# A change to a kernel

A Trainium2 kernel in raw Bass. Each change is traced through the code before it is run; then its result is given, and at the end why.

## The inputs

From the reference program:

~~~python
kernel_name = 'mk_cond_resid_d1_seqx_r2_6301cc'
_drawn_inputs = setup_inputs
def setup_inputs(seed: int=0):
    np.random.seed(seed)
    _w = jnp.asarray
    def _rec_inputs():
        import jax
        import jax.numpy as jnp
        _rk = jax.random.key(seed)
        x = -0.0002928 + 1 * jax.random.normal(jax.random.fold_in(_rk, 1), (8, 512, 512), jnp.float32)
        _lenS = 512 - jax.random.randint(jax.random.fold_in(_rk, 7), (8,), 0, max(1, 512 // 4) + 1, jnp.int32)
        _lenS2 = 512 - jax.random.randint(jax.random.fold_in(_rk, 8), (8,), 0, max(1, 512 // 4) + 1, jnp.int32)
        cond_1024 = 0.0061147 + 1.02565 * jax.random.normal(jax.random.fold_in(_rk, 11), (8, 512), jnp.float32)
        return (x, cond_1024)
    x, cond_1024 = _rec_inputs()
    def _L0_cond_setup():
        import jax, jax.numpy as jnp
        import numpy as np
        D_MODEL = 512
        NUM_HEADS = 16
        HEAD_DIM = D_MODEL // NUM_HEADS
        def _split_heads(t):
            B, S, _ = t.shape
            return t.reshape(B, S, NUM_HEADS, HEAD_DIM).transpose(0, 2, 1, 3)
        key = jax.random.key(seed)
        ks = jax.random.split(key, 8)
        B, S = (4, 512)
        scale = 1.0 / np.sqrt(D_MODEL)
        return {'x': jax.random.normal(ks[0], (B, S, D_MODEL), jnp.float32), 'tokens': jax.random.normal(ks[1], (B, 1, D_MODEL), jnp.float32), 'Wq': jax.random.normal(ks[2], (D_MODEL, D_MODEL), jnp.float32) * scale, 'bq': jnp.zeros((D_MODEL,), jnp.float32), 'Wk': jax.random.normal(ks[3], (D_MODEL, D_MODEL), jnp.float32) * scale, 'bk': jnp.zeros((D_MODEL,), jnp.float32), 'Wv': jax.random.normal(ks[4], (D_MODEL, D_MODEL), jnp.float32) * scale, 'bv': jnp.zeros((D_MODEL,), jnp.float32)}
    _L0_cond_all = _L0_cond_setup()
    _L0_cond_in = {k: v for k, v in _L0_cond_all.items() if k in ('Wq', 'bq', 'Wk', 'bk', 'Wv', 'bv')}
    del _L0_cond_all
    return {'x': x, 'cond_1024': cond_1024, 'L0_cond_Wq': _L0_cond_in['Wq'], 'L0_cond_bq': _L0_cond_in['bq'], 'L0_cond_Wk': _L0_cond_in['Wk'], 'L0_cond_bk': _L0_cond_in['bk'], 'L0_cond_Wv': _L0_cond_in['Wv'], 'L0_cond_bv': _L0_cond_in['bv']}
def setup_inputs(seed=0):
    import zlib
    import numpy as np
    out = dict(_drawn_inputs(seed))
    spreads = {'L0_cond_bq': (0.0, 0.38), 'L0_cond_bk': (0.0, 0.8), 'L0_cond_bv': (0.0, 0.1)}
    factors = {}
    for name, (base, spread) in spreads.items():
        noise = np.random.default_rng([zlib.crc32(name.encode()), seed]).standard_normal(out[name].shape)
        drawn = base * np.exp(spread * noise) if base else spread * noise
        out[name] = jnp.asarray(drawn.astype(out[name].dtype))
    for name, factor in factors.items():
        out[name] = (out[name] * factor).astype(out[name].dtype)
    return out
~~~

## The kernel

This version passes the check below. Parts that the changes do not touch are left out, as marked.

~~~python
from contextlib import ExitStack
import concourse.bass as bass
from concourse import mybir
F32 = mybir.dt.float32
F32R = mybir.dt.float32r
ALU = mybir.AluOpType
ACT = mybir.ActivationFunctionType
AXX = mybir.AxisListType.X
P = 128
B, S, D = 8, 512, 512
H, HD = 16, 32
KC = D // P
G = B * KC
NSLOT = 3
NB = 2
SLOTS = 16
SCALE = float(HD) ** -0.5
FIN = 4
WARM = 3
MAX_LEAD = 9
PROJ = (0, 1, 3, 3, 3, 3, 3, 3, 3, 3, 3, 3, 2, 1, 1, 1)
VALUES_AT = 1
TURN_AT = 9
V_AT, X_AT, Q_HI_AT, K_HI_AT = 4, 5, 10, 16
Q_LO_AT, K_LO_AT = 11, 17
FINISH_AT = (1, 1, 1, 1)
SUMS_AT = (4, 6)
END_Q_HI_AT, END_Q_LO_AT, END_K_HI_AT, END_K_LO_AT, END_V_AT = 4, 5, 10, 11, 16
END_MAXIMA = ((1, 1, 1, 1, 1, 1, 1, 1, 1, 1, 1, 1, 1, 1, 1, 1), (1, 1, 1, 1, 1, 1, 1, 0, 0, 0, 0, 0, 0, 0, 0, 0))
END_VALUES_AT = ((5, 11), (4, 10), (3, 9))
END_TOTALS_AT = ((2, 15), (3, 3), (3, 12))
END_SUMS_AT = 13
LAST_EARLY_AT = 12
END_KEY_SUMS_AT = 504
def cond_attention(nc, xT, condT, wqT, wkT, wvT, biasT, outT):
    with ExitStack() as ctx:
        def sb(name, shape, dt=F32):
            return ctx.enter_context(nc.sbuf_tensor(name, shape, dt))
        def sem(name):
            return ctx.enter_context(nc.semaphore(name))
        Qs = sb("Qs", [P, NSLOT, 4, S], F32R)
        Ks = sb("Ks", [P, NSLOT, 4, S], F32R)
        Pt = sb("Pt", [P, KC, 4, S])
        A = sb("A", [P, 4, S])
        room = nc.sbuf_base
        sb("weights", [P, 6, KC, D])
        Wh = nc.alloc_sbuf_tensor_at("Wh", [P, 3, KC, D], F32R, offset=room)
        Wl = nc.alloc_sbuf_tensor_at("Wl", [P, 3, KC, D], F32R, offset=room + 4 * 3 * KC * D)
        Pt2 = nc.alloc_sbuf_tensor_at("Pt2", [P, KC, 4, S], F32, offset=room)
        A2 = nc.alloc_sbuf_tensor_at("A2", [P, 4, S], F32, offset=room + 4 * KC * 4 * S)
        ends = nc.alloc_sbuf_tensor_at("ends", [P, 4, S], F32, offset=room + 4 * (KC + 1) * 4 * S)
        Xh = sb("Xh", [P, 2, KC, S], F32R)
        Xl = sb("Xl", [P, 2, KC, S], F32R)
        V = sb("V", [P, 2, KC, D])
        xr = sb("xr", [P, 2, S])
        hi = sb("hi", [P, 2, S], F32R)
        lo = sb("lo", [P, 2, S], F32R)
# ... lines 58 to 60 left out
        rc = sb("rc", [P, 16])
        mf = sb("mf", [P, 2, 16])
        mx = sb("mx", [P, 2, 32], F32R)
        mt = sb("mt", [P, 2, 32])
        ones = sb("ones", [P, HD])
# ... lines 66 to 71 left out
        bank = [ctx.enter_context(nc.psum_tensor(f"bank{i}", [P, 512], F32)) for i in range(8)]
        MXB = bank[0:2]
        STB = bank[2:4]
        OB = bank[4:6]
        RB = bank[6:8]
# ... lines 77 to 96 left out
        a_wv = sem("a_wv")
# ... lines 98 to 106 left out
        v_lo = sem("v_lo")
        v_mx = sem("v_mx")
        v_mt = sem("v_mt")
        v_s = sem("v_s")
        v_f = sem("v_f")
        v_mh = sem("v_mh")
        v_ml = sem("v_ml")
        t_tc = sem("t_tc")
        t_tb = sem("t_tb")
        t_pj = sem("t_pj")
        t_vj = sem("t_vj")
        t_mx = sem("t_mx")
        t_st = sem("t_st")
        t_pv = sem("t_pv")
        t_l = sem("t_l")
        wdram = [wqT, wkT, wvT]
        wraw = [Pt[:, i, :, :] for i in range(3)]
        xraw = Pt[:, 3, :, :]
        part = [rr, ot]
        RANGES = ((0, 1), (1, 2), (2, 4))
        turns = {}
        def ring_bank(use):
            return RB[turns[use] % NB]
        def freed(use):
            kind, g = use
            return {"q": (v_lo, 2 * g + 1), "k": (v_lo, 2 * g + 2), "v": (a_v, g + 1)}[kind]
        def v_bank():
            return ring_bank(("v", G - 1))
        def k_bank():
            return ring_bank(("k", G - 1))
        THREE = SLOTS * (G - 3) + 4
        def st_bank(u):
            return (STB + [v_bank()])[(u - THREE) % 3] if u >= THREE else STB[u % 2]
        def o_bank(g):
            return {G - 3: k_bank(), G - 2: OB[1], G - 1: OB[0]}[g] if g >= G - 3 else OB[g % 2]
        def stacked(qk, g):
            return (Xh, Xl)[qk][:, 0, :, :] if g == G - 1 else (Qs, Ks)[qk][:, g % NSLOT, :, :]
        def exponentials(g):
            return Pt2 if g in (G - 3, G - 1) else Pt
        def added_up(g):
            return {G - 3: A2[:, :, :], G - 2: V[:, 0, :, :]}[g] if g >= G - 3 else A[:, :, :]
        def res_rows(g):
            i = g - (G - 4)
            return (hi, lo)[i // 2][:, i % 2, :].bitcast(F32) if i >= 0 else res[:, :]
        def out_rows(g):
            return ends[:, g - (G - 4), :] if g >= G - 4 else ot[:, :]
        def st_unit(g, kc, j):
            return SLOTS * g + 4 * kc + j + 1
        def finished(g, i):
            return FIN * g + i
        def due(t, n, at, ahead, first=0):
            g = t - at // SLOTS + ahead
            return g if n == at % SLOTS and first <= g < G else None
        def tensor_program(e):
            order = []
            def take(use):
                turns[use] = len(order)
                order.append(use)
                if len(order) > NB:
                    e.wait_ge(*freed(order[-1 - NB]))
                return ring_bank(use)
            def x_wait(b, kc):
                if b == 0:
                    e.wait_ge(v_x, kc + 1)
                else:
                    e.wait_ge(p_x, KC * (b - 1) + kc + 1)
            def project_qk(qk, g, n):
# ... lines 174 to 187 left out
                if n == 11:
                    m.then_inc(t_pj, 1)
            def weights_wait(qk, c, i):
                if i == 0:
                    e.wait_ge(a_w, 2 * c + qk + 1)
                elif i == 2 and c < 2:
                    e.wait_ge(v_w, 2 * c + qk + 1)
                elif i == 2:
                    e.wait_ge(p_w, KC + 2 * (c - 2) + qk + 1)
            def warm_up():
                e.wait_ge(v_c, 2)
                for i in range(WARM):
                    e.matmul(MXB[0][:, 0:256], res[:, 0:P], res[:, 0:256], start=True, stop=True)
            def condition(qk, i):
                c0, c1 = RANGES[i]
                if qk == 0 and i == 0:
                    e.wait_ge(d_c, 16)
                if i >= 1:
                    e.wait_ge(a_tc, 2 * (i - 1) + qk + 1)
                for c in range(c0, c1):
                    e.wait_ge(d_w[qk][c], 16)
                for kc in range(KC):
                    m = e.matmul(STB[qk][32 * kc:32 * kc + 32, c0 * P:c1 * P], cT[:, kc, :],
                                 wraw[qk][:, c0:c1, kc * P:(kc + 1) * P], start=True, stop=True)
                m.then_inc(t_tc, 1)
            def condition_sum(qk, i):
                c0, c1 = RANGES[i]
                if qk == 0 and i == 0:
                    e.wait_ge(p_sel, 5)
                else:
                    e.wait_ge(v_tb, 2 * i + qk)
                e.wait_ge(a_tc, 2 * i + qk + 1)
                for c in range(c0, c1):
                    m = e.matmul(OB[0][:, (qk * KC + c) * B:(qk * KC + c + 1) * B], part[qk][:, c * P:(c + 1) * P],
                                 sel[:, 0:B], start=True, stop=True)
                m.then_inc(t_tb, 1)
            def project_v(g, n):
                b, c = divmod(g, KC)
                kc, i = divmod(n, 3)
                use = ("v", g)
                if n == 0:
                    take(use)
                if i == 0 and g == 0:
                    e.wait_ge(p_w, kc + 1)
                if i == 0 and c == 0:
                    x_wait(b, kc)
                x, w = ((Xh, Wh), (Xl, Wh), (Xh, Wl))[i]
                m = e.matmul(ring_bank(use)[:, :], x[:, b % 2, kc, c * P:(c + 1) * P], w[:, 2, kc, :],
                             start=(n == 0), stop=(n == 11))
                if n == 11:
                    m.then_inc(t_vj, 1)
            def project(kind, g, n):
                if kind == "v":
                    project_v(g, n)
                else:
                    project_qk("qk".index(kind), g, n)
            def maxima(u, total=None):
                g, m = divmod(u, SLOTS)
                qc, j = divmod(m, 4)
                sl = g % NSLOT
                q, k = stacked(0, g), stacked(1, g)
                if u >= 2:
                    e.wait_ge(v_mx, u - 1)
                if total is not None:
                    e.wait_ge(v_f, finished(total, 1))
                if m == 0:
                    e.wait_ge(d_st[sl][0], 16 * 3 * (g // NSLOT + 1))
                    e.wait_ge(d_st[sl][1], 16 * 3 * (g // NSLOT + 1))
                e.matmul(MXB[u % 2][:, :], q[0:96, j, qc * P:(qc + 1) * P], k[0:96, j, :],
                         start=True, stop=True).then_inc(t_mx, 1)
            def scores(g, n):
                kc, j = divmod(n, 4)
                q, k = stacked(0, g), stacked(1, g)
                if n == 0:
                    e.wait_ge(d_mr[g % 2], 64 * (g // 2 + 1))
                    if g < NSLOT:
                        e.wait_ge(p_ks, g + 1)
                    if g == G - 1:
                        e.wait_ge(d_ks, 16)
                u = SLOTS * g + n
                if u < 2:
                    e.wait_ge(a_tc, 5 + u)
                elif u < THREE:
                    e.wait_ge(a_e, u - 1)
                elif u < THREE + 2:
                    e.wait_ge(a_e, THREE)
                elif u == THREE + 2:
                    e.wait_ge(a_v, G)
                else:
                    e.wait_ge(a_e, u - 2)
                e.matmul(st_bank(u)[:, :], k[0:98, j, kc * P:(kc + 1) * P], q[0:98, j, :],
                         start=True, stop=True).then_inc(t_st, 1)
            def values(g, chunks):
                b, c = divmod(g, KC)
                if chunks[0] == 0:
                    if g == G - 3:
                        e.wait_ge(v_lo, 2 * G)
                    elif g >= G - 2:
                        e.wait_ge(v_f, finished(g - 3, FIN))
                    elif g >= 2:
                        e.wait_ge(v_f, finished(g - 2, FIN))
                if g == 0:
                    e.wait_ge(v_tb, 6)
                for kc in chunks:
                    if c == 0:
                        e.wait_ge(a_v, KC * b + kc + 1)
                    e.wait_ge(a_e, st_unit(g, kc, 3))
                    for j in range(4):
                        h = 4 * c + j
                        m = e.matmul(o_bank(g)[32 * j:32 * j + 32, :], V[:, b % 2, kc, h * HD:(h + 1) * HD],
                                     exponentials(g)[:, kc, j, :], start=(kc == 0), stop=(kc == KC - 1))
                    m.then_inc(t_pv, 1)
            def totals(g, bk):
                e.wait_ge(v_s, 2 * (g + 1))
                for j in range(4):
                    m = e.matmul(bk[32 * j:32 * j + 32, 0:16], sel[:, :], part_sums[:, g % 2, j, :],
                                 start=True, stop=True)
                m.then_inc(t_l, 1)
            def end_totals(g):
                if g == G - 5:
                    e.wait_ge(v_mx, SLOTS * G - 1)
                else:
                    e.wait_ge(v_f, finished(g - 1, 1))
                totals(g, MXB[0])
            def last_sums(g, bk, parts):
                for kc in parts:
                    if kc < 0:
                        e.wait_ge(p_a, 3 * g + 1)
                    else:
                        e.wait_ge(a_e, st_unit(g, kc, 3))
                    for j in range(4):
                        m = e.matmul(bk[32 * j:32 * j + 32, :], ones[:, :],
                                     added_up(g)[:, j, :] if kc < 0 else exponentials(g)[:, kc, j, :],
                                     start=(kc <= 0), stop=(kc == KC - 1))
                if parts[-1] == KC - 1:
                    m.then_inc(t_l, 1)
            warm_up()
# ... lines 325 to 344 left out
            first = [(k, g, n) for k, g in (("v", 0), ("v", 1), ("v", 2), ("q", 2), ("k", 2)) for n in range(12)]
            done = 0
            for u in range(SLOTS + MAX_LEAD):
                maxima(u)
                if u in (3, 4):
                    condition(u - 3, 2)
                if u in (7, 8):
                    condition_sum(u - 7, 2)
                more = 2 if u < SLOTS else 3
                for k, g, n in first[done:done + more]:
                    project(k, g, n)
                done += more
            for k, g, n in first[done:]:
                project(k, g, n)
            for t in range(G - 3):
                work = [(k, t + 3, n) for k in ("vqk" if t < G - 4 else "qkv") for n in range(12)]
                done = 0
                for n in range(SLOTS):
                    scores(t, n)
                    u = SLOTS * (t + 1) + n + MAX_LEAD
                    maxima(u, t - 2 if n == VALUES_AT + 1 and t >= 2 else None)
                    for k, g, i in work[done:done + PROJ[n]]:
                        project(k, g, i)
                    done += PROJ[n]
                    if n == VALUES_AT and t >= 1:
                        if t >= 2:
                            e.wait_ge(v_mx, u)
                            totals(t - 2, MXB[(u + 1) % 2])
                        values(t - 1, range(KC))
            u = SLOTS * (G - 2) + MAX_LEAD
            for i in range(3):
                t = G - 3 + i
                for n in range(SLOTS):
                    scores(t, n)
                    if i < 2:
                        for _ in range(END_MAXIMA[i][n]):
                            maxima(u)
                            u += 1
                    if n == END_VALUES_AT[i][0]:
                        values(t - 1, (0, 1))
                    if n == END_VALUES_AT[i][1]:
                        values(t - 1, (2, 3))
                    for g in range(3):
                        if (i + 1, n) == END_TOTALS_AT[g]:
                            end_totals(G - 5 + g)
                    if i == 2 and n == END_SUMS_AT:
                        e.wait_ge(v_mx, SLOTS * G)
                        last_sums(G - 2, MXB[1], (-1, 2, 3))
                    if i == 2 and n == LAST_EARLY_AT:
                        values(G - 1, (0, 1))
            e.wait_ge(v_f, finished(G - 3, 1))
            last_sums(G - 1, MXB[0], (0, 1, 2))
            values(G - 1, (2,))
            last_sums(G - 1, MXB[0], (3,))
            values(G - 1, (3,))
        def scalar_program(e):
            def w_hi(qk, c):
                e.wait_ge(d_w[qk][c], 16)
                e.activation(Wh[:, qk, c, :], wraw[qk][:, c, :], ACT.Copy).then_inc(a_w, 1)
            def wv_hi(kc):
                e.wait_ge(d_w[2][kc], 16)
                e.activation(Wh[:, 2, kc, :], wraw[2][:, kc, :], ACT.Copy).then_inc(a_wv, 1)
            def x0_hi(kc):
                e.wait_ge(d_x0[kc], 16)
                e.activation(Xh[:, 0, kc, :], xraw[:, kc, :], ACT.Copy).then_inc(a_x, 1)
            def x_hi(b, kc):
                n = KC * (b - 1) + kc
                e.wait_ge(d_x[n % 2], 16 * (n // 2 + 1))
                if b >= 2 and kc == 0:
                    e.wait_ge(t_pj, 2 * KC * (b - 1))
                    e.wait_ge(t_vj, KC * (b - 1))
                e.activation(Xh[:, b % 2, kc, :], xr[:, n % 2, :], ACT.Copy).then_inc(a_x, 1)
            def copy_part(qk, i):
                c0, c1 = RANGES[i]
                e.wait_ge(t_tc, 2 * i + qk + 1)
                e.activation(part[qk][:, c0 * P:c1 * P], STB[qk][:, c0 * P:c1 * P], ACT.Copy).then_inc(a_tc, 1)
            def qk_hi(qk, g):
                b, c = divmod(g, KC)
                e.wait_ge(t_pj, 2 * g + qk + 1)
                if b == 0:
                    e.wait_ge(v_tb, 2 * min(c, 2) + qk + 1)
                if g >= 1:
                    e.wait_ge(d_st[(g - 1) % NSLOT][qk], 16 * 3 * ((g - 1) // NSLOT + 1))
                e.activation(hi[:, qk, :], ring_bank(("qk"[qk], g))[:, :], ACT.Identity,
                             bias=tb[:, qk, c, b:b + 1]).then_inc(a_hi, 1)
            def v_copy(g):
                b, c = divmod(g, KC)
                e.wait_ge(t_vj, g + 1)
                if b >= 2 and c == 0:
                    e.wait_ge(t_pv, KC * KC * (b - 1))
                e.activation(V[:, b % 2, c, :], ring_bank(("v", g))[:, :], ACT.Copy).then_inc(a_v, 1)
            def exps(g, n):
                kc, j = divmod(n, 4)
                u = SLOTS * g + n
                if n == 0 and g == G - 3:
                    e.wait_ge(t_pj, 2 * G)
                    e.wait_ge(t_vj, G)
                elif j == 0 and g >= 1 and g != G - 3:
                    before = g - 1 if g < G - 3 else g - 2
                    e.wait_ge(t_pv, KC * before + kc + 1)
                    e.wait_ge(p_a, 3 * before + max(kc, 1))
                e.wait_ge(t_st, u + 1)
                e.activation(exponentials(g)[:, kc, j, :], st_bank(u)[:, :], ACT.Exp, scale=SCALE).then_inc(a_e, 1)
# ... lines 448 to 476 left out
            for g in range(3):
                v_copy(g)
            x_hi(1, 2)
            qk_hi(0, 2)
            qk_hi(1, 2)
            for t in range(G):
                for n in range(SLOTS):
                    exps(t, n)
                    if (g := due(t, n, V_AT if t < G - 4 else END_V_AT, 3, 3)) is not None and (t < G - 4 or g == G - 1):
                        v_copy(g)
                    if (g := due(t, n, X_AT, 3, 3)) is not None and g + KC < G:
                        x_hi(g // KC + 1, g % KC)
                    if (g := due(t, n, Q_HI_AT if t < G - 4 else END_Q_HI_AT, 3, 3)) is not None:
                        qk_hi(0, g)
                    if (g := due(t, n, K_HI_AT, 3, 3)) is not None and g < G - 1:
                        qk_hi(1, g)
                    if t == G - 4 and n == END_K_HI_AT:
                        qk_hi(1, G - 1)
        def vector_program(e):
            def w_lo(qk, c):
                e.wait_ge(a_w, 2 * c + qk + 1)
                e.tensor_tensor(Wl[:, qk, c, :], wraw[qk][:, c, :], Wh[:, qk, c, :].bitcast(F32),
                                ALU.subtract).then_inc(v_w, 1)
            def x0_lo(kc):
                e.wait_ge(a_x, kc + 1)
                e.tensor_tensor(Xl[:, 0, kc, :], xraw[:, kc, :], Xh[:, 0, kc, :].bitcast(F32),
                                ALU.subtract).then_inc(v_x, 1)
            def bias(qk, i):
                c0, c1 = RANGES[i]
                e.wait_ge(t_tb, 2 * i + qk + 1)
                if i == 0 and qk == 0:
                    e.wait_ge(v_b2, 1)
                e.tensor_tensor(tb[:, qk, c0:c1, :],
                                OB[0][:, (qk * KC + c0) * B:(qk * KC + c1) * B].rearrange("p (c b) -> p c b", b=B),
                                b2[:, qk, c0:c1].unsqueeze(2).to_broadcast([P, c1 - c0, B]), ALU.add).then_inc(v_tb, 1)
            def qk_lo(qk, g):
                b, c = divmod(g, KC)
                e.wait_ge(a_hi, 2 * g + qk + 1)
                if g >= 1:
                    e.wait_ge(d_st[(g - 1) % NSLOT][qk], 16 * 3 * ((g - 1) // NSLOT + 1))
                e.scalar_tensor_tensor(lo[:, qk, :], ring_bank(("qk"[qk], g))[:, :], tb[:, qk, c, b:b + 1],
                                       hi[:, qk, :].bitcast(F32), ALU.add, ALU.subtract).then_inc(v_lo, 1)
            def row_maxima(u):
                g, m = divmod(u, SLOTS)
                qc, j = divmod(m, 4)
                if m == 0 and g >= 2:
                    e.wait_ge(p_ml, g - 1)
                e.wait_ge(t_mx, u + 1)
                e.reduce_max(mf[:, g % 2, 4 * j + qc:4 * j + qc + 1], MXB[u % 2][:, :], AXX).then_inc(v_mx, 1)
            def last_parts(g):
                e.wait_ge(v_mx, SLOTS * (g + 1))
                e.wait_ge(v_mt, g - 1)
                e.tensor_copy(mx[:, g % 2, 0:16], mf[:, g % 2, :]).then_inc(v_mh, 1)
                e.wait_ge(v_mh, g - (G - 2) + 1)
                e.tensor_tensor(mx[:, g % 2, 16:32], mf[:, g % 2, :], mx[:, g % 2, 0:16].bitcast(F32),
                                ALU.subtract).then_inc(v_ml, 1)
            def maxima_turned(g):
                if g < G - 2:
                    e.wait_ge(p_ml, g + 1)
                else:
                    e.wait_ge(v_ml, g - (G - 2) + 1)
                if g >= 2:
                    e.wait_ge(d_mr[g % 2], 64 * (g // 2))
                e.transpose(mt[:, g % 2, :], mx[:, g % 2, :].bitcast(F32)).then_inc(v_mt, 1)
            def key_sums(g, i):
                if i == 0:
                    e.wait_ge(p_a, 3 * (g + 1))
                    if g >= 2:
                        e.wait_ge(t_l, g - 1)
                e.tensor_reduce(part_sums[:, g % 2, 2 * i:2 * i + 2, :].rearrange("p j n -> p (j n)"),
                                added_up(g)[:, 2 * i:2 * i + 2, :].rearrange("p j (n i) -> p (j n) i", i=32), AXX, ALU.add,
                                apply_transpose=True).then_inc(v_s, 1)
            def sums_inverted(g, bk):
                e.wait_ge(t_l, g + 1)
                if g >= 1:
                    e.wait_ge(v_f, finished(g - 1, FIN))
                e.reciprocal(rc[:, :], bk[:, 0:16]).then_inc(v_f, 1)
            def last_sums_inverted(g, bk):
                e.wait_ge(t_l, g + 1)
                e.wait_ge(v_f, finished(g - 1, FIN))
                e.transpose(rr[:, :], bk[:, :]).then_inc(v_s, 1)
                e.wait_ge(v_s, g + G - 1)
                e.reciprocal(rc[:, :], rr[:, :].rearrange("p (n i) -> p n i", i=32)[:, :, 0]).then_inc(v_f, 1)
            def inverse_turned(g):
                e.wait_ge(v_f, finished(g, 1))
                e.transpose(rr[:, :].rearrange("p (n i) -> p n i", i=32),
                            rc[:, :].unsqueeze(2).to_broadcast([P, 16, 32])).then_inc(v_f, 1)
            def normalised(g):
                O = o_bank(g)
                e.wait_ge(v_f, finished(g, 2))
                e.wait_ge(t_pv, KC * (g + 1))
                e.tensor_tensor(O[:, :], O[:, :], rr[:, :], ALU.mult).then_inc(v_f, 1)
            def added(g):
                O = o_bank(g)
                c = g % KC
                e.wait_ge(v_f, finished(g, 3))
                if g < G - 4:
                    e.wait_ge(d_res, 16 * (g + 1))
                else:
                    e.wait_ge(d_res_last, 64)
                if 1 <= g < G - 4:
                    e.wait_ge(d_out, 16 * g)
                e.scalar_tensor_tensor(out_rows(g), O[:, :], bqk[:, 2, c:c + 1], res_rows(g),
                                       ALU.add, ALU.add).then_inc(v_f, 1)
            e.memset(cT[:, :, :], 0.0).then_inc(v_c, 1)
            e.memset(res[:, 0:256], 0.0).then_inc(v_c, 1)
# ... lines 583 to 592 left out
            for g in (0, 1):
                for qk in (0, 1):
                    bias(qk, g)
                    qk_lo(qk, g)
            for u in range(SLOTS + MAX_LEAD):
                row_maxima(u)
                if u in (7, 8):
                    bias(u - 7, 2)
                if u == SLOTS + 3:
                    maxima_turned(0)
            for qk in (0, 1):
                qk_lo(qk, 2)
            for t in range(G - 3):
                for n in range(SLOTS):
                    row_maxima(SLOTS * (t + 1) + n + MAX_LEAD)
                    if (g := due(t, n, TURN_AT, 1, 1)) is not None:
                        maxima_turned(g)
                    if (g := due(t, n, Q_LO_AT if t < G - 4 else END_Q_LO_AT, 3, 3)) is not None:
                        qk_lo(0, g)
                    if t == G - 4 and n == END_K_LO_AT:
                        qk_lo(1, G - 1)
                    if (g := due(t, n, FINISH_AT[0], -2)) is not None:
                        sums_inverted(g, MXB[(SLOTS + VALUES_AT + 1 + MAX_LEAD) % 2])
                    if (g := due(t, n, FINISH_AT[1], -2)) is not None:
                        inverse_turned(g)
                    if (g := due(t, n, FINISH_AT[2], -2)) is not None:
                        normalised(g)
                    if (g := due(t, n, FINISH_AT[3], -2)) is not None:
                        added(g)
                    if (g := due(t, n, K_LO_AT, 3, 3)) is not None:
                        qk_lo(1, g)
                    if (g := due(t, n, SUMS_AT[0], -1)) is not None:
                        key_sums(g, 0)
                    if (g := due(t, n, SUMS_AT[1], -1)) is not None:
                        key_sums(g, 1)
            def finish(g):
                sums_inverted(g, MXB[0])
                inverse_turned(g)
                normalised(g)
                added(g)
            for u in range(SLOTS * (G - 2) + MAX_LEAD, SLOTS * G):
                row_maxima(u)
                if u == END_KEY_SUMS_AT:
                    key_sums(G - 4, 0)
                    key_sums(G - 4, 1)
                if u % SLOTS == SLOTS - 1:
                    last_parts(u // SLOTS)
                    maxima_turned(u // SLOTS)
            finish(G - 5)
            finish(G - 4)
            key_sums(G - 3, 0)
            key_sums(G - 3, 1)
            finish(G - 3)
            last_sums_inverted(G - 2, MXB[1])
            inverse_turned(G - 2)
            normalised(G - 2)
            added(G - 2)
            last_sums_inverted(G - 1, MXB[0])
            inverse_turned(G - 1)
            normalised(G - 1)
            added(G - 1)
        def pool_program(e):
            def x_lo(b, kc):
                n = KC * (b - 1) + kc
                e.wait_ge(a_x, KC + n + 1)
                e.tensor_tensor(Xl[:, b % 2, kc, :], xr[:, n % 2, :], Xh[:, b % 2, kc, :].bitcast(F32),
                                ALU.subtract).then_inc(p_x, 1)
            def parts(g):
                e.wait_ge(v_mx, SLOTS * (g + 1))
                if g >= 2:
                    e.wait_ge(v_mt, g - 1)
                e.tensor_copy(mx[:, g % 2, 0:16], mf[:, g % 2, :]).then_inc(p_mh, 1)
                e.wait_ge(p_mh, g + 1)
                e.tensor_tensor(mx[:, g % 2, 16:32], mf[:, g % 2, :], mx[:, g % 2, 0:16].bitcast(F32),
                                ALU.subtract).then_inc(p_ml, 1)
            def add(g, kc):
                if kc == 1 and g == G - 3:
                    e.wait_ge(t_pj, 2 * G)
                    e.wait_ge(t_vj, G)
                elif kc == 1 and g == G - 2:
                    e.wait_ge(t_pv, KC * (G - KC))
                elif kc == 1 and g >= 1:
                    e.wait_ge(v_s, 2 * g)
                if kc > 1:
                    e.wait_ge(p_a, 3 * g + kc - 1)
                e.wait_ge(a_e, st_unit(g, kc, 3))
                sums, ex = added_up(g), exponentials(g)
                e.tensor_tensor(sums, ex[:, 0, :, :] if kc == 1 else sums, ex[:, kc, :, :], ALU.add).then_inc(p_a, 1)
            e.memset(sel[:, :], 0.0).then_inc(p_sel, 1)
            for j in range(4):
# ... lines 683 to 685 left out
            e.wait_ge(p_sel, 5)
            for sl in range(NSLOT):
                e.memset(Ks[96:98, sl, :, :].bitcast(F32), -1.0).then_inc(p_ks, 1)
            e.wait_ge(p_ks, NSLOT)
            for kc in range(KC):
                e.wait_ge(a_wv, kc + 1)
                e.tensor_tensor(Wl[:, 2, kc, :], wraw[2][:, kc, :], Wh[:, 2, kc, :].bitcast(F32),
                                ALU.subtract).then_inc(p_w, 1)
            for c in (2, 3):
                for qk in (0, 1):
                    e.wait_ge(a_w, 2 * c + qk + 1)
                    e.tensor_tensor(Wl[:, qk, c, :], wraw[qk][:, c, :], Wh[:, qk, c, :].bitcast(F32),
                                    ALU.subtract).then_inc(p_w, 1)
            x_lo(1, 0)
            x_lo(1, 1)
            parts(0)
            x_lo(1, 2)
            for t in range(G - 3):
                if t >= 1:
                    add(t - 1, 3)
                b, kc = divmod(t + 3, KC)
                if b + 1 < B:
                    x_lo(b + 1, kc)
                parts(t + 1)
                add(t, 1)
                add(t, 2)
            add(G - 4, 3)
            add(G - 3, 1)
            add(G - 3, 2)
            add(G - 3, 3)
            add(G - 2, 1)
        def sync_program(e):
            def w(i, n):
                e.dma_start(wraw[i][:, n, :], wdram[i][n]).then_inc(d_w[i][n], 16)
            def load_x0(kc):
                e.dma_start(xraw[:, kc, :], xT[0, kc * P:(kc + 1) * P, :]).then_inc(d_x0[kc], 16)
            def stack(qk, g):
                sl = g % NSLOT
                dst = stacked(qk, g)
                if g == G - 1:
                    e.wait_ge(t_pj, 2 * (G - KC))
                    e.wait_ge(t_vj, G - KC)
                elif g >= NSLOT and qk == 0:
                    e.wait_ge(t_st, SLOTS * (g - NSLOT + 1))
                e.wait_ge(a_hi, 2 * g + qk + 1)
                for r in ((0, 1), (0, 2))[qk]:
                    e.dma_start(dst[r:96:3, :, :].bitcast(F32),
                                hi[:, qk, :].bitcast(F32)).then_inc(d_st[sl][qk], 16)
                e.wait_ge(v_lo, 2 * g + qk + 1)
                r = (2, 1)[qk]
                e.dma_start(dst[r:96:3, :, :].bitcast(F32),
                            lo[:, qk, :].bitcast(F32)).then_inc(d_st[sl][qk], 16)
            def maxima_rows(g):
                if NSLOT <= g < G - 1:
                    e.wait_ge(t_st, SLOTS * (g - NSLOT + 1))
                e.wait_ge(v_mt, g + 1)
                rows = stacked(0, g)[96:98, :, :].rearrange("h j (q a i) -> h (j q) a i", a=4, i=32)
                for a in range(4):
                    e.dma_start(rows[:, :, a, :].bitcast(F32),
                                mt[32 * a:32 * a + 32, g % 2, :]).then_inc(d_mr[g % 2], 16)
            def load_x(b, kc):
                n = KC * (b - 1) + kc
                if n >= 2:
                    e.wait_ge(p_x, n - 1)
                e.dma_start(xr[:, n % 2, :], xT[b, kc * P:(kc + 1) * P, :]).then_inc(d_x[n % 2], 16)
            def load_res(g):
                b, c = divmod(g, KC)
                if g >= G - 4:
                    for qk in (0, 1):
                        e.wait_ge(d_st[(G - 1) % NSLOT][qk], 16 * 3 * ((G - 1) // NSLOT + 1))
                elif g >= 1:
                    e.wait_ge(v_f, finished(g - 1, FIN))
                e.dma_start(res_rows(g), xT[b, c * P:(c + 1) * P, :]).then_inc(d_res if g < G - 4 else d_res_last, 16)
            def store(g):
                b, c = divmod(g, KC)
                e.wait_ge(v_f, finished(g, FIN))
                e.dma_start(outT[b, c * P:(c + 1) * P, :], out_rows(g)).then_inc(d_out, 16)
            load_x0(0)
# ... lines 764 to 784 left out
            for t in range(G - 3):
# ... lines 786 to 795 left out
                if t == G - 4:
                    e.wait_ge(t_pj, 2 * (G - KC))
                    e.wait_ge(t_vj, G - KC)
                    e.dma_start(Xl[96:98, 0, :, :].bitcast(F32), Ks[96:98, 0, :, :].bitcast(F32)).then_inc(d_ks, 16)
                    stack(0, G - 1)
                maxima_rows(t + 1)
# ... lines 802 to 812 left out
        def _(e):
            tensor_program(e)
        @block.scalar
        def _(e):
            scalar_program(e)
        @block.vector
        def _(e):
            vector_program(e)
        @block.gpsimd
        def _(e):
            pool_program(e)
        @block.sync
        def _(e):
            sync_program(e)
def kernel(x, cond_1024, L0_cond_Wq, L0_cond_bq, L0_cond_Wk, L0_cond_bk, L0_cond_Wv, L0_cond_bv):
# ... lines 828 to 830 left out
    def rows(a):
        return np.ascontiguousarray(np.asarray(a))
    def heads_inner(a):
        a = np.asarray(a)
        return a.reshape(KC, 4, HD, -1).transpose(0, 2, 1, 3).reshape(a.shape)
    def chunks(a):
        return a.reshape(KC, P, KC, P).transpose(2, 1, 0, 3).reshape(KC, P, D)
# ... lines 838 to 847 left out
    args = [nc.dram_tensor(n, a.shape, mybir.dt.from_np(a.dtype), kind="ExternalInput").ap()
            for n, a in arrays.items()]
    out = nc.dram_tensor("outT", (B, D, S), F32, kind="ExternalOutput").ap()
# ... lines 851 to 854 left out
~~~

## The check

Each version is built for the chip and then run in the instruction-level simulator with its race detector on. The run must end, and the outputs must be finite and agree with the reference within bounds. A version can fail by a data race, a semaphore race, a deadlock, NaN or inf, wrong values, a read of memory that it has not written, or a refusal by the build. The simulator fills memory that was never written with NaN and refuses most reads of bytes that still belong to an earlier tile.

## Change 1, to the kernel above

~~~diff
--- before.py
+++ after.py
@@ -25,13 +25,14 @@
 Q_LO_AT, K_LO_AT = 11, 17
 FINISH_AT = (1, 1, 1, 1)
 SUMS_AT = (4, 6)
-END_Q_HI_AT, END_Q_LO_AT, END_K_HI_AT, END_K_LO_AT, END_V_AT = 4, 5, 10, 11, 16
-END_MAXIMA = ((1, 1, 1, 1, 1, 1, 1, 1, 1, 1, 1, 1, 1, 1, 1, 1), (1, 1, 1, 1, 1, 1, 1, 0, 0, 0, 0, 0, 0, 0, 0, 0))
-END_VALUES_AT = ((5, 11), (4, 10), (3, 9))
-END_TOTALS_AT = ((2, 15), (3, 3), (3, 12))
+END_MAXIMA = ((1, 1, 1, 1, 1, 1, 1, 1, 1, 2, 2, 2, 2, 2, 2, 2), (1, 1, 1, 1, 1, 1, 1, 1, 1, 1, 1, 1, 1, 1, 1, 1))
+END_PROJ = ((0, 1, 3, 3, 3, 3, 3, 3, 2, 1, 1, 1, 2, 2, 2, 2), (1, 1, 1, 1, 0, 0, 0, 0, 0, 0, 0, 0, 0, 0, 0, 0))
+END_Q_HI_AT, END_Q_LO_AT, END_K_HI_AT, END_K_LO_AT, END_V_AT = 6, 7, 10, 11, 4
+END_VALUES_AT = ((1,), (5, 11), (4, 10), (3, 9))
+END_TOTALS_AT = ((2, 1), (2, 9), (3, 9))
 END_SUMS_AT = 13
+END_KEY_SUMS_AT = 14
 LAST_EARLY_AT = 12
-END_KEY_SUMS_AT = 504
 def cond_attention(nc, xT, condT, wqT, wkT, wvT, biasT, outT):
     with ExitStack() as ctx:
         def sb(name, shape, dt=F32):
@@ -44,11 +45,14 @@
         A = sb("A", [P, 4, S])
         room = nc.sbuf_base
         sb("weights", [P, 6, KC, D])
-        Wh = nc.alloc_sbuf_tensor_at("Wh", [P, 3, KC, D], F32R, offset=room)
-        Wl = nc.alloc_sbuf_tensor_at("Wl", [P, 3, KC, D], F32R, offset=room + 4 * 3 * KC * D)
+        after = room + 4 * 4 * KC * D
+        Wh = nc.alloc_sbuf_tensor_at("Wh", [P, 2, KC, D], F32R, offset=room)
+        Wl = nc.alloc_sbuf_tensor_at("Wl", [P, 2, KC, D], F32R, offset=room + 4 * 2 * KC * D)
+        Wvh = nc.alloc_sbuf_tensor_at("Wvh", [P, KC, D], F32R, offset=after)
+        Wvl = nc.alloc_sbuf_tensor_at("Wvl", [P, KC, D], F32R, offset=after + 4 * KC * D)
         Pt2 = nc.alloc_sbuf_tensor_at("Pt2", [P, KC, 4, S], F32, offset=room)
-        A2 = nc.alloc_sbuf_tensor_at("A2", [P, 4, S], F32, offset=room + 4 * KC * 4 * S)
-        ends = nc.alloc_sbuf_tensor_at("ends", [P, 4, S], F32, offset=room + 4 * (KC + 1) * 4 * S)
+        A2 = nc.alloc_sbuf_tensor_at("A2", [P, 4, S], F32, offset=after)
+        ends = nc.alloc_sbuf_tensor_at("ends", [P, 4, S], F32, offset=after + 4 * KC * D)
         Xh = sb("Xh", [P, 2, KC, S], F32R)
         Xl = sb("Xl", [P, 2, KC, S], F32R)
         V = sb("V", [P, 2, KC, D])
@@ -134,7 +138,7 @@
             return ring_bank(("v", G - 1))
         def k_bank():
             return ring_bank(("k", G - 1))
-        THREE = SLOTS * (G - 3) + 4
+        THREE = SLOTS * (G - 2)
         def st_bank(u):
             return (STB + [v_bank()])[(u - THREE) % 3] if u >= THREE else STB[u % 2]
         def o_bank(g):
@@ -231,8 +235,8 @@
                     e.wait_ge(p_w, kc + 1)
                 if i == 0 and c == 0:
                     x_wait(b, kc)
-                x, w = ((Xh, Wh), (Xl, Wh), (Xh, Wl))[i]
-                m = e.matmul(ring_bank(use)[:, :], x[:, b % 2, kc, c * P:(c + 1) * P], w[:, 2, kc, :],
+                x, w = ((Xh, Wvh), (Xl, Wvh), (Xh, Wvl))[i]
+                m = e.matmul(ring_bank(use)[:, :], x[:, b % 2, kc, c * P:(c + 1) * P], w[:, kc, :],
                              start=(n == 0), stop=(n == 11))
                 if n == 11:
                     m.then_inc(t_vj, 1)
@@ -281,7 +285,7 @@
                 b, c = divmod(g, KC)
                 if chunks[0] == 0:
                     if g == G - 3:
-                        e.wait_ge(v_lo, 2 * G)
+                        e.wait_ge(v_ml, 1)
                     elif g >= G - 2:
                         e.wait_ge(v_f, finished(g - 3, FIN))
                     elif g >= 2:
@@ -304,10 +308,8 @@
                                  start=True, stop=True)
                 m.then_inc(t_l, 1)
             def end_totals(g):
-                if g == G - 5:
-                    e.wait_ge(v_mx, SLOTS * G - 1)
-                else:
-                    e.wait_ge(v_f, finished(g - 1, 1))
+                e.wait_ge(v_mx, SLOTS * G)
+                e.wait_ge(v_f, finished(g - 1, 1))
                 totals(g, MXB[0])
             def last_sums(g, bk, parts):
                 for kc in parts:
@@ -356,8 +358,8 @@
                 done += more
             for k, g, n in first[done:]:
                 project(k, g, n)
-            for t in range(G - 3):
-                work = [(k, t + 3, n) for k in ("vqk" if t < G - 4 else "qkv") for n in range(12)]
+            for t in range(G - 4):
+                work = [(k, t + 3, n) for k in "vqk" for n in range(12)]
                 done = 0
                 for n in range(SLOTS):
                     scores(t, n)
@@ -371,26 +373,31 @@
                             e.wait_ge(v_mx, u)
                             totals(t - 2, MXB[(u + 1) % 2])
                         values(t - 1, range(KC))
-            u = SLOTS * (G - 2) + MAX_LEAD
-            for i in range(3):
-                t = G - 3 + i
+            u = SLOTS * (G - 3) + MAX_LEAD
+            work = [(k, G - 1, n) for k in "qkv" for n in range(12)]
+            done = 0
+            for i in range(4):
+                t = G - 4 + i
                 for n in range(SLOTS):
                     scores(t, n)
-                    if i < 2:
-                        for _ in range(END_MAXIMA[i][n]):
-                            maxima(u)
-                            u += 1
+                    for m in range(END_MAXIMA[i][n] if i < 2 else 0):
+                        maxima(u, t - 2 if i == 0 and n == VALUES_AT + 1 and m == 0 else None)
+                        u += 1
+                    for k, g, p in work[done:done + END_PROJ[i][n] if i < 2 else 0]:
+                        project(k, g, p)
+                        done += 1
+                    if i == 0 and n == VALUES_AT:
+                        e.wait_ge(v_mx, u - 1)
+                        totals(t - 2, MXB[u % 2])
                     if n == END_VALUES_AT[i][0]:
-                        values(t - 1, (0, 1))
-                    if n == END_VALUES_AT[i][1]:
+                        values(t - 1, range(KC) if len(END_VALUES_AT[i]) == 1 else (0, 1))
+                    elif n in END_VALUES_AT[i]:
                         values(t - 1, (2, 3))
-                    for g in range(3):
-                        if (i + 1, n) == END_TOTALS_AT[g]:
-                            end_totals(G - 5 + g)
-                    if i == 2 and n == END_SUMS_AT:
-                        e.wait_ge(v_mx, SLOTS * G)
+                    if (i, n) in END_TOTALS_AT:
+                        end_totals(G - 5 + END_TOTALS_AT.index((i, n)))
+                    if i == 3 and n == END_SUMS_AT:
                         last_sums(G - 2, MXB[1], (-1, 2, 3))
-                    if i == 2 and n == LAST_EARLY_AT:
+                    if i == 3 and n == LAST_EARLY_AT:
                         values(G - 1, (0, 1))
             e.wait_ge(v_f, finished(G - 3, 1))
             last_sums(G - 1, MXB[0], (0, 1, 2))
@@ -403,7 +410,7 @@
                 e.activation(Wh[:, qk, c, :], wraw[qk][:, c, :], ACT.Copy).then_inc(a_w, 1)
             def wv_hi(kc):
                 e.wait_ge(d_w[2][kc], 16)
-                e.activation(Wh[:, 2, kc, :], wraw[2][:, kc, :], ACT.Copy).then_inc(a_wv, 1)
+                e.activation(Wvh[:, kc, :], wraw[2][:, kc, :], ACT.Copy).then_inc(a_wv, 1)
             def x0_hi(kc):
                 e.wait_ge(d_x0[kc], 16)
                 e.activation(Xh[:, 0, kc, :], xraw[:, kc, :], ACT.Copy).then_inc(a_x, 1)
@@ -438,7 +445,6 @@
                 u = SLOTS * g + n
                 if n == 0 and g == G - 3:
                     e.wait_ge(t_pj, 2 * G)
-                    e.wait_ge(t_vj, G)
                 elif j == 0 and g >= 1 and g != G - 3:
                     before = g - 1 if g < G - 3 else g - 2
                     e.wait_ge(t_pv, KC * before + kc + 1)
@@ -482,8 +488,10 @@
             for t in range(G):
                 for n in range(SLOTS):
                     exps(t, n)
-                    if (g := due(t, n, V_AT if t < G - 4 else END_V_AT, 3, 3)) is not None and (t < G - 4 or g == G - 1):
+                    if (g := due(t, n, V_AT, 3, 3)) is not None and g < G - 1:
                         v_copy(g)
+                    if t == G - 3 and n == END_V_AT:
+                        v_copy(G - 1)
                     if (g := due(t, n, X_AT, 3, 3)) is not None and g + KC < G:
                         x_hi(g // KC + 1, g % KC)
                     if (g := due(t, n, Q_HI_AT if t < G - 4 else END_Q_HI_AT, 3, 3)) is not None:
@@ -521,20 +529,22 @@
                 qc, j = divmod(m, 4)
                 if m == 0 and g >= 2:
                     e.wait_ge(p_ml, g - 1)
+                to = k_bank() if g == G - 1 else mf[:, g % 2, :]
                 e.wait_ge(t_mx, u + 1)
-                e.reduce_max(mf[:, g % 2, 4 * j + qc:4 * j + qc + 1], MXB[u % 2][:, :], AXX).then_inc(v_mx, 1)
-            def last_parts(g):
-                e.wait_ge(v_mx, SLOTS * (g + 1))
-                e.wait_ge(v_mt, g - 1)
-                e.tensor_copy(mx[:, g % 2, 0:16], mf[:, g % 2, :]).then_inc(v_mh, 1)
-                e.wait_ge(v_mh, g - (G - 2) + 1)
-                e.tensor_tensor(mx[:, g % 2, 16:32], mf[:, g % 2, :], mx[:, g % 2, 0:16].bitcast(F32),
+                e.reduce_max(to[:, 4 * j + qc:4 * j + qc + 1], MXB[u % 2][:, :], AXX).then_inc(v_mx, 1)
+            def last_parts():
+                e.wait_ge(v_mx, SLOTS * G)
+                e.wait_ge(v_mt, G - 2)
+                m, g = k_bank()[:, 0:16], G - 1
+                e.tensor_copy(mx[:, g % 2, 0:16], m).then_inc(v_mh, 1)
+                e.wait_ge(v_mh, 1)
+                e.tensor_tensor(mx[:, g % 2, 16:32], m, mx[:, g % 2, 0:16].bitcast(F32),
                                 ALU.subtract).then_inc(v_ml, 1)
             def maxima_turned(g):
-                if g < G - 2:
+                if g < G - 1:
                     e.wait_ge(p_ml, g + 1)
                 else:
-                    e.wait_ge(v_ml, g - (G - 2) + 1)
+                    e.wait_ge(v_ml, 1)
                 if g >= 2:
                     e.wait_ge(d_mr[g % 2], 64 * (g // 2))
                 e.transpose(mt[:, g % 2, :], mx[:, g % 2, :].bitcast(F32)).then_inc(v_mt, 1)
@@ -602,9 +612,12 @@
                     maxima_turned(0)
             for qk in (0, 1):
                 qk_lo(qk, 2)
+            u = SLOTS + MAX_LEAD
             for t in range(G - 3):
                 for n in range(SLOTS):
-                    row_maxima(SLOTS * (t + 1) + n + MAX_LEAD)
+                    for _ in range(1 if t < G - 4 else END_MAXIMA[0][n]):
+                        row_maxima(u)
+                        u += 1
                     if (g := due(t, n, TURN_AT, 1, 1)) is not None:
                         maxima_turned(g)
                     if (g := due(t, n, Q_LO_AT if t < G - 4 else END_Q_LO_AT, 3, 3)) is not None:
@@ -612,7 +625,7 @@
                     if t == G - 4 and n == END_K_LO_AT:
                         qk_lo(1, G - 1)
                     if (g := due(t, n, FINISH_AT[0], -2)) is not None:
-                        sums_inverted(g, MXB[(SLOTS + VALUES_AT + 1 + MAX_LEAD) % 2])
+                        sums_inverted(g, MXB[u % 2])
                     if (g := due(t, n, FINISH_AT[1], -2)) is not None:
                         inverse_turned(g)
                     if (g := due(t, n, FINISH_AT[2], -2)) is not None:
@@ -630,15 +643,14 @@
                 inverse_turned(g)
                 normalised(g)
                 added(g)
-            for u in range(SLOTS * (G - 2) + MAX_LEAD, SLOTS * G):
+            maxima_turned(G - 2)
+            for u in range(SLOTS * (G - 1), SLOTS * G):
                 row_maxima(u)
-                if u == END_KEY_SUMS_AT:
-                    key_sums(G - 4, 0)
-                    key_sums(G - 4, 1)
-                if u % SLOTS == SLOTS - 1:
-                    last_parts(u // SLOTS)
-                    maxima_turned(u // SLOTS)
+            last_parts()
+            maxima_turned(G - 1)
             finish(G - 5)
+            key_sums(G - 4, 0)
+            key_sums(G - 4, 1)
             finish(G - 4)
             key_sums(G - 3, 0)
             key_sums(G - 3, 1)
@@ -667,7 +679,6 @@
                                 ALU.subtract).then_inc(p_ml, 1)
             def add(g, kc):
                 if kc == 1 and g == G - 3:
-                    e.wait_ge(t_pj, 2 * G)
                     e.wait_ge(t_vj, G)
                 elif kc == 1 and g == G - 2:
                     e.wait_ge(t_pv, KC * (G - KC))
@@ -689,7 +700,7 @@
             e.wait_ge(p_ks, NSLOT)
             for kc in range(KC):
                 e.wait_ge(a_wv, kc + 1)
-                e.tensor_tensor(Wl[:, 2, kc, :], wraw[2][:, kc, :], Wh[:, 2, kc, :].bitcast(F32),
+                e.tensor_tensor(Wvl[:, kc, :], wraw[2][:, kc, :], Wvh[:, kc, :].bitcast(F32),
                                 ALU.subtract).then_inc(p_w, 1)
             for c in (2, 3):
                 for qk in (0, 1):
@@ -709,6 +720,7 @@
                 parts(t + 1)
                 add(t, 1)
                 add(t, 2)
+            parts(G - 2)
             add(G - 4, 3)
             add(G - 3, 1)
             add(G - 3, 2)
~~~

### Trace

1. Hunks in order.
- Constants: `END_MAXIMA`, new `END_PROJ`, the `END_*_AT` positions, one more entry in `END_VALUES_AT`.
- SBUF: `Wh`/`Wl` shrink to two weights; `Wvh`, `Wvl`, `A2` and `ends` sit at `after`.
- `THREE` becomes 480 (G=32): the rotation over STB[0], STB[1], v_bank.
- `project_v` reads `Wvh`/`Wvl`; `values(29)` waits `v_ml`; `end_totals` waits `v_mx` and `v_f`.
- Tensor loop: t=28 moves into the end loop.
- Scalar: `wv_hi`, the `exps(29,0)` wait, `v_copy(31)` at t=29 n=4.
- Vector: group-31 maxima go to `k_bank()`; `last_parts` serves 31 only; `key_sums(28)` moves after `finish(27)`.
- Pool: `add(29,1)` loses `t_pj`; the value-weight split uses the new names; `parts(30)` is added.

2. Bytes. KC·D·4 = 8192. `Wh` is [0,16384) and `Wl` [16384,32768) from `room`. `after` = 32768, `Wvh` [32768,40960), `Wvl` [40960,49152). `weights` is 6·8192 = 49152, so all fits and nothing grows. `Pt2` takes 32768 bytes, exactly `Wh`+`Wl`. `A2` covers `Wvh`; `ends` covers `Wvl`. `Wvh` is written by `wv_hi` and `Wvl` by pool behind `a_wv`; `project_v(0)` waits `p_w`, kc+1. Both new names have writers before readers. The body of `project_qk` is left out; it uses the q/k weights, indices 0 and 1.

3. Is dropping `t_vj` before `exps(29,0)` safe? It writes `Pt2`, over q/k weights only, and `t_pj >= 64` means every q/k projection is complete. `add(29,1)` writes `A2` over `Wvh` and still waits `t_vj >= 32`. `ends` is first written by `added(28)`, behind `t_l >= 29`, incremented by `end_totals(28)` at i=2. TensorE matmuls complete in program order, and the v31 projection precedes that. Closed.

4. Counts. `END_MAXIMA[0]` = 9+14 = 23 and `[1]` = 16. u runs 16·29+9 = 473 to 496 to 512. `END_PROJ[0]` sums to 32 and `[1]` to 4, total 36 = 3·12. The vector loop at t=28 uses the same 23, leaving u=496, then handles 496..511. Both sides match.

5. Totals at t=28, n=1. Tensor has issued 473 and 474, so u=475. It waits `v_mx >= 474` and uses MXB[1], whose last user was 473. Vector at n=1 also has u=475, giving MXB[1]. For t=0 vector's u at n=1 is 27, again bank 1. `maxima(475)` at n=2, m=0 waits `finished(26,1)`. This closes the bank parity.

6. Projection flow at t=28. Cumulative: 13 after n=5, 24 after n=11. q31 completes at n=5 and `qk_hi(0,31)` follows exps n=6. `qk_lo` is at n=7. k31 completes at n=11; scalar waits for it after exps n=10. Does tensor n=11 need more than scalar has done? `scores(28,11)` is unit 459 and waits `a_e >= 458`; scalar has 459. `maxima(487)` waits `v_mx >= 486`; vector does 486 and 487 before `qk_lo(1,31)`. No cycle. Ring: v31 starts at n=12 and waits `v_lo >= 63`, given at vector n=7. Takes 93, 94, 95 put q31 in RB[1], k31 in RB[0], v31 in RB[1].

7. Group 30 maxima. `maxima(480)` is at n=7 and waits for `stack` 30, with k30 hi at t=28 n=0 and lo at n=1. `row_maxima(480)` waits `p_ml >= 29`, so `parts(28)` has read mf[0]. Pool's `parts(30)` waits `v_mx >= 496` and `v_mt >= 29`, so mx[0] is free. Before it pool needs `add(28,2)`, `a_e >= 460`. `maxima_turned(30)` waits `p_ml >= 31` and `d_mr[0] >= 960`, the 15 row writes of groups 0..28. It then makes `v_mt` 31.

8. Group 31. `reduce_max` writes 16 fp32 columns of RB[0], one PSUM input, 4-byte output: legal on VectorE. `last_parts` reads one PSUM tensor and one SBUF tensor, legal too. Could a write at unit 496 hit the k31 projection while it is read? `maxima(496)` waits `d_st[1][1] >= 528`, whose last DMA waits `v_lo >= 64`; `row_maxima` waits `t_mx >= 497`. Both scalar's and vector's reads are therefore finished. `last_parts` waits `v_mx >= 512`, then `v_mh`; `maxima_turned(31)` waits `v_ml >= 1`. mx[1] is guarded by `v_mt >= 30`, mt[1] by `d_mr[1] >= 960`.

9. Next writer of RB[0]: `values(29)` at t=30 n=4, waiting `v_ml >= 1`. That increment belongs to the last of vector's reads of the bank, and the VectorE queue is FIFO. v31 writes RB[1], another bank, so no collision occurs with `reduce_max`.

10. Score banks. Units 480 and 481 wait `a_e >= 480`, freeing STB[0] (478) and STB[1] (479). Unit 482 takes RB[1] after `a_v >= 32`. From 483 on `a_e >= u-2` covers the user three back. v31 completes at t=29 n=3; scalar copies it after exps unit 468, reachable because tensor's scores n=4 follow. `values(28,(2,3))` at n=11 needs `a_v >= 32`, already produced. `v_copy(31)` is skipped at t=28 by `g < G - 1`, so it occurs once.

11. End totals. (2,1): group 27, `v_mx >= 512`, `v_s >= 56` from `key_sums(27)` in vector's t=28 loop. Can vector reach 512 by then? Tensor issues all maxima by the end of t=29, and `maxima(496)` at t=29 n=0 needs `stack` 31 and `v_mx >= 495`. (2,9): group 28 waits `finished(27,1)` and `v_s >= 58`. Vector must complete `finish(27)` first: `t_l >= 28` comes from (2,1), `t_pv >= 112` from `values(27)` at t=28. `key_sums(28)` then needs `p_a >= 87`, from `add(28,3)`, `a_e >= 464`. (3,9): group 29 waits `finished(28,1)` and `v_s >= 60`; `finish(28)` has `t_pv >= 116` from t=29 and `key_sums(29)` needs `a_e >= 480`. No cycle in the printed lines.

12. Other end waits. `last_sums(30)` drops its `v_mx` wait, but `end_totals` already waited 512 on the same engine. `values(30)` at (3,3) waits `finished(27,4)` and `values(31)` at (3,12) waits `finished(28,4)`; vector reaches both before needing later tensor work. `A` keeps group 28's sums until `key_sums(28)`, since groups 29 and 30 write `A2` and V[0]. V[0] waits `t_pv >= 112`. `part_sums[0]` for group 28 is guarded by `t_l >= 27`.

13. The sync tail and part of its loop are left out. `finish(27)` depends on `load_res(27)` and `store(26)` there. The needed events (`v_mt` 31 and 32, then `v_f` of 27) still come from vector in the same order as before. Beside `v_mt` 31, `maxima_rows(30)` needs `t_st >= 448` only. `maxima(496)` now precedes scores(29,1), but the printed `stack` needs nothing from group 29's scores.

14. Weighing. Counts, parity, overlays and bank hand-offs agree, and no printed wait forms a cycle. The riskiest new access is `reduce_max` into `k_bank()`; the `d_st` wait in `maxima(496)` closes its start and `e.wait_ge(v_ml, 1)` its end. What remains open is the order of the unprinted sync tail. The forecast is a pass.

Verdict before the run: it passes the check (chance of passing: 87 in 100).

### Result

The version passed the check.

## Why change 1 passed

A near version deadlocked:

~~~text
DeadlockException: Deadlock detected!
simulate(): machine quiescent with 5 timeline(s) still parked — deadlock:
  Core 0: DVE is stuck at I-8063 (EventSemaphore, just before kernel.py:566): t_l (Sem165) is 31 and must be >= 32. Everything found on this core that adds to it has run; PE I-4536 (Matmult, kernel.py:321) is the last in program order.
  Core 0: PL is stuck at I-9353 (EventSemaphore, just after kernel.py:702): barrier_Pool_Activation_PE_DVE_SP_gather (Sem96) is 2 and must be >= 4. DVE I-9348 (Drain, just after kernel.py:588) would add 1, but comes 9 instructions after I-8063, where DVE is stuck; 1 more instruction would add to it.
[cut]
~~~

From that version to this one (the hunks that bear on the fault; 4 others are left out):

~~~diff
--- before.py
+++ after.py
@@ -27,10 +27,10 @@
 SUMS_AT = (4, 6)
 END_MAXIMA = ((1, 1, 1, 1, 1, 1, 1, 1, 1, 2, 2, 2, 2, 2, 2, 2), (1, 1, 1, 1, 1, 1, 1, 1, 1, 1, 1, 1, 1, 1, 1, 1))
-END_PROJ = ((0, 1, 2, 2, 2, 2, 2, 2, 2, 2, 2, 2, 2, 1, 0, 0), (1, 2, 2, 1, 0, 1, 1, 2, 2, 0, 0, 0, 0, 0, 0, 0))
-END_Q_HI_AT, END_Q_LO_AT, END_K_HI_AT, END_K_LO_AT, END_V_AT = 7, 8, 14, 15, 9
-END_VALUES_AT = ((1, 1), (4, 12), (4, 10), (3, 9))
-END_TOTALS_AT = ((1, 4), (2, 6), (3, 9))
+END_PROJ = ((0, 1, 3, 3, 3, 3, 3, 3, 2, 1, 1, 1, 2, 2, 2, 2), (1, 1, 1, 1, 0, 0, 0, 0, 0, 0, 0, 0, 0, 0, 0, 0))
+END_Q_HI_AT, END_Q_LO_AT, END_K_HI_AT, END_K_LO_AT, END_V_AT = 6, 7, 10, 11, 4
+END_VALUES_AT = ((1,), (5, 11), (4, 10), (3, 9))
+END_TOTALS_AT = ((2, 1), (2, 9), (3, 9))
 END_SUMS_AT = 13
-END_KEY_SUMS_AT = 16
+END_KEY_SUMS_AT = 14
 LAST_EARLY_AT = 12
 def cond_attention(nc, xT, condT, wqT, wkT, wvT, biasT, outT):
@@ -375,26 +375,25 @@
                         values(t - 1, range(KC))
             u = SLOTS * (G - 3) + MAX_LEAD
+            work = [(k, G - 1, n) for k in "qkv" for n in range(12)]
+            done = 0
             for i in range(4):
                 t = G - 4 + i
-                work = [(k, G - 1, n) for k in ("qk", "v", "", "")[i] for n in range(12)]
-                done = 0
                 for n in range(SLOTS):
                     scores(t, n)
                     for m in range(END_MAXIMA[i][n] if i < 2 else 0):
-                        maxima(u, t - 2 if i < 2 and n == END_VALUES_AT[i][0] + 1 and m == 0 else None)
+                        maxima(u, t - 2 if i == 0 and n == VALUES_AT + 1 and m == 0 else None)
                         u += 1
                     for k, g, p in work[done:done + END_PROJ[i][n] if i < 2 else 0]:
                         project(k, g, p)
                         done += 1
+                    if i == 0 and n == VALUES_AT:
+                        e.wait_ge(v_mx, u - 1)
+                        totals(t - 2, MXB[u % 2])
                     if n == END_VALUES_AT[i][0]:
-                        if i < 2:
-                            e.wait_ge(v_mx, u - 1)
-                            totals(t - 2, MXB[u % 2])
-                        values(t - 1, (0, 1))
-                    if n == END_VALUES_AT[i][1]:
+                        values(t - 1, range(KC) if len(END_VALUES_AT[i]) == 1 else (0, 1))
+                    elif n in END_VALUES_AT[i]:
                         values(t - 1, (2, 3))
-                    for g in (1, 2):
-                        if (i - 1, n) == END_TOTALS_AT[g]:
-                            end_totals(G - 5 + g)
+                    if (i, n) in END_TOTALS_AT:
+                        end_totals(G - 5 + END_TOTALS_AT.index((i, n)))
                     if i == 3 and n == END_SUMS_AT:
                         last_sums(G - 2, MXB[1], (-1, 2, 3))
~~~

The easiest break was the count of `t_l`. VectorE's last inversion, `last_sums_inverted(G - 1, MXB[0])`, waits for `t_l` at 32, one increment per group. Here totals(26) comes at i = 0, and `if (i, n) in END_TOTALS_AT:` issues groups 27, 28 and 29 at (2, 1), (2, 9) and (3, 9). Two `last_sums` groups follow, so 27 + 3 + 2 = 32.

The near version tested `(i - 1, n) == END_TOTALS_AT[g]` for g in (1, 2). Entry (2, 6) fired at i = 3, but (3, 9) needed i = 4, which `range(4)` never reaches. Group 29's totals were never issued. Group 27's were issued beside the values at i = 1, so the sum was 27 + 1 + 1 + 2 = 31, the value in the message, with every increment run. The wait for group 29, `t_l` at 30, was met by group 30's increment, so VectorE stalled only at the last group. The rule, that a wait needs as many increments as it counts, comes from the code and the message.

The new reuse of `k_bank()` holds too. `maxima(496)` waits for `d_st`, after both reads of the projection, and `values(29)` waits on `e.wait_ge(v_ml, 1)` after the last read of the maxima.

The trace in hindsight. The forecast was right. Step 11 decided it: it placed the totals of groups 27, 28 and 29 at (2,1), (2,9) and (3,9) and checked what each waits for, though it never summed `t_l` to 32. Steps 8 and 9 closed the new PSUM use. Step 2 leaned on the left-out `project_qk`, and step 13 on the left-out sync tail; the pass settles that doubt for the simulator. Behaviour on a chip: not run.

To carry over. When a tail loop's position table is re-indexed, check that every entry names a loop index that is reached, and sum the increments up to the last wait's value.
